# A change to a kernel

A Trainium2 kernel in Tile for eight cores. Each change is traced through the code before it is run; then its result is given, and at the end why.

## The inputs

From the reference program:

~~~python
kernel_name = 'mk_vit_tower_d1_tok_img2048_r4_a6f3b7'
~~~

The reference program's inputs, by name, type and shape, before any split over the cores:

~~~text
x: bfloat16 [16, 192, 64, 2]
L0_tok_log_dt: bfloat16 [192]
L0_tok_B_ri: bfloat16 [192, 64, 2]
L0_tok_inv_A_real: bfloat16 [192, 64]
L0_tok_A_imag: bfloat16 [192, 64]
L0_attn_weight_qkv: bfloat16 [3072, 512]
L0_attn_weight_proj: bfloat16 [512, 2048]
L0_ffn_router_weight: bfloat16 [64, 512]
L0_ffn_router_bias: bfloat16 [64]
L0_ffn_expert_bias: bfloat16 [64, 512]
~~~

## The kernel

This version passes the check below.

~~~python
import math
from contextlib import ExitStack
import ml_dtypes
import numpy as np
from concourse import mybir
from concourse.kernels.custom_comms.mesh import tile_mesh_alltoall_device, tile_mesh_allgather_device
F32 = mybir.dt.float32
I32 = mybir.dt.int32
I16 = mybir.dt.int16
BF16 = mybir.dt.bfloat16
ACT = mybir.ActivationFunctionType
ALU = mybir.AluOpType
AX = mybir.AxisListType
NCORE = 8
B, H, N, L = 16, 192, 64, 512
HL = H // NCORE
CB = B // NCORE
TOK = CB * H
NA = L // 128
NH, NKV, D = 16, 4, 128
E_ = 64
GROUPS = [list(range(8))]
TWO_PI = 2.0 * math.pi
SIN_SCALE = TWO_PI * (1.0 - 1e-6) / 65536.0
NEG = -1.0e30
EPS = 1e-5
def input_shard_spec():
    ax = ("core_a", "core_b", "hbm")
    return {
        "x": (None, ax, None, None),
        "L0_tok_log_dt": (ax,),
        "L0_tok_B_ri": (ax, None, None),
        "L0_tok_inv_A_real": (ax, None),
        "L0_tok_A_imag": (ax, None),
        "L0_attn_weight_qkv": (ax, None),
        "L0_attn_weight_proj": (None, ax),
    }
NW = HL * 128
NG = 2 * HL * NA
B1, B0 = 8, 16
HM = 16
NM = HM * (B1 + B0)
ND = (HL - HM) * 128
KF, KR = 100, 56
MAGIC = 12582912.0
MAGIC_TURN = MAGIC * 65536.0
def _tables():
    bf = ml_dtypes.bfloat16
    df = np.zeros((KF, NW + NG), np.float32)
    dr = np.zeros((KR, NM + NG + ND), np.float32)
    for h in range(HL):
        for piece in range(3):
            row = 32 * piece + h
            df[row, NG + h * 128 : NG + (h + 1) * 128] = np.arange(128) - 64
            for g in range(2):
                o = g * HL * NA + h * NA
                df[row, o : o + NA] = 128.0 * np.arange(NA) + 64
        for piece in range(2):
            row = 32 * piece + h
            if h < HM:
                dr[row, h * B1 : (h + 1) * B1] = B0 * np.arange(B1)
                o = HM * B1 + h * B0
                dr[row, o : o + B0] = np.arange(B0)
            else:
                o = NM + NG + (h - HM) * 128
                dr[row, o : o + 128] = np.arange(128)
            for g in range(2):
                o = g * HL * NA + h * NA
                dr[row, NM + o : NM + o + NA] = 128.0 * np.arange(NA)
    df[96, NG:] = 1.0
    df[97, : HL * NA] = 1.0
    df[98, HL * NA : NG] = 1.0
    df[99, NG:] = 1.0
    off = np.zeros((128, 128), np.float32)
    q = 16384.0
    off[96, 0::2] = q
    off[97, 0::2], off[97, 1::2] = q, -q
    off[98, :] = 2 * q
    off[99] = MAGIC
    swap = np.zeros((128, 128), np.float32)
    swap[np.arange(128), np.arange(128) ^ 1] = 1.0
    ident = np.eye(128, dtype=np.float32)
    i = np.arange(128)
    mask0 = np.where(i[None, :] <= i[:, None], 0.0, NEG)
    mask1 = np.where(np.arange(64)[None, :] <= (i % 64)[:, None], 0.0, NEG)
    consts = np.concatenate([ident, off, swap, mask0, mask1], axis=1)
    return df.astype(bf), dr.astype(bf), consts.astype(bf)
def kernel(tc, ins, outs):
    nc = tc.nc
    out = outs[0]
    df_np, dr_np, consts_np = _tables()
    df_d = nc.inline_tensor(df_np)
    dr_d = nc.inline_tensor(dr_np)
    consts_d = nc.inline_tensor(consts_np)
    x, log_dt, B_ri = ins["x"], ins["L0_tok_log_dt"], ins["L0_tok_B_ri"]
    invA, A_im = ins["L0_tok_inv_A_real"], ins["L0_tok_A_imag"]
    wqkv, wproj = ins["L0_attn_weight_qkv"], ins["L0_attn_weight_proj"]
    wr, rb, eb = ins["L0_ffn_router_weight"], ins["L0_ffn_router_bias"], ins["L0_ffn_expert_bias"]
    V, G, A, T = nc.vector, nc.gpsimd, nc.scalar, nc.tensor
    with ExitStack() as st:
        const = st.enter_context(tc.tile_pool(name="const", bufs=1))
        big = st.enter_context(tc.tile_pool(name="big", bufs=1))
        psum = st.enter_context(tc.psum_pool(name="psum", bufs=1))
        ssm_cm = tc.tile_pool(name="ssm", bufs=1)
        ssm = ssm_cm.__enter__()
        def ps(shape, dt, tag, name):
            return psum.tile(shape, dt, tag=tag, bufs={"q": 3, "s": 2, "t": 1, "o": 2}[tag], name=name)
        aim_b = ssm.tile([HL, N], BF16, name="aim_b")
        inv_b = ssm.tile([HL, N], BF16, name="inv_b")
        ldt_b = ssm.tile([HL, 1], BF16, name="ldt_b")
        bri = ssm.tile([HL, N, 2], BF16, name="bri")
        cst = const.tile([128, 576], BF16, name="cst")
        df = ssm.tile([KF, NW + NG], BF16, name="df")
        dr = ssm.tile([KR, NM + NG + ND], BF16, name="dr")
        xin = ssm.tile([128, 3, N * 2], BF16, name="xin")
        wq_nat = ssm.tile([128, 3, 512], BF16, name="wq_nat")
        wp_nat = const.tile([128, 4, 256], BF16, name="wp_nat")
        wr_nat = const.tile([E_, 512], BF16, name="wr_nat")
        rb_t = const.tile([1, E_], BF16, name="rb_t")
        eb_t = const.tile([E_ + 1, 512], BF16, name="eb_t")
        nc.sync.dma_start(out=inv_b[:], in_=invA[:, :])
        A.dma_start(out=ldt_b[:], in_=log_dt[:].unsqueeze(1))
        nc.sync.dma_start(out=aim_b[:], in_=A_im[:, :])
        A.dma_start(out=cst[:, 0:256], in_=consts_d[:, 0:256])
        nc.sync.dma_start(out=dr[:], in_=dr_d[:, :])
        A.dma_start(out=bri[:], in_=B_ri[:, :, :])
        nc.sync.dma_start(out=df[:, 0:1216], in_=df_d[:, 0:1216])
        nc.sync.dma_start(out=wq_nat[:], in_=wqkv[:, :].rearrange("(j p) f -> p j f", p=128))
        nc.sync.dma_start(
            out=xin[:],
            in_=x[:, :, :, :].rearrange("c h n r -> (c h) (n r)").rearrange("(j p) f -> p j f", p=128),
        )
        nc.sync.dma_start(out=df[:, 1216:], in_=df_d[:, 1216:])
        nc.sync.dma_start(out=cst[:, 256:], in_=consts_d[:, 256:])
        nc.sync.dma_start(out=wp_nat[:], in_=wproj[:, :].rearrange("(m p) e -> p m e", p=128))
        nc.sync.dma_start(out=wr_nat[:], in_=wr[:, :])
        nc.sync.dma_start(out=rb_t[:], in_=rb[:].unsqueeze(0))
        nc.sync.dma_start(out=eb_t[0:E_], in_=eb[:, :])
        ident = cst[:, 0:128]
        swap = cst[:, 256:384]
        mask0 = cst[:, 384:512]
        mask1 = cst[:, 512:576]
        epst = const.tile([128, 1], F32, name="epst")
        G.memset(epst[:], EPS)
        lr = ssm.tile([KR, 128], BF16, name="lr")
        G.memset(lr[:], 0.0)
        onesd = const.tile([128, 128], BF16, name="onesd")
        G.memset(onesd[:], 1.0 / L)
        ones = const.tile([1, 128], BF16, name="ones")
        G.memset(ones[:], 1.0)
        order = tc.manual_schedule(
            engines={mybir.EngineType.PE, mybir.EngineType.DVE, mybir.EngineType.Activation, mybir.EngineType.Pool}
        )
        order.__enter__()
        warm = ssm.tile([1, 1], F32, name="warm")
        A.activation(warm[:], epst[0:1], ACT.Exp)
        P2 = [HL, N, 2]
        def flat(t):
            return t.rearrange("h n r -> h (n r)")
        def two(ap):
            return ap.unsqueeze(2).broadcast_to(P2)
        dt = ssm.tile([HL, 1], F32, name="dt")
        A.activation(dt[:], ldt_b[:], ACT.Exp)
        eA = ssm.tile(P2, F32, name="eA")
        A.activation(eA[:], two(inv_b[:]), ACT.Exp)
        par = ssm.tile([HL, 5, N, 2], BF16, name="par")
        V.tensor_copy(par[:, 0], ldt_b[:].unsqueeze(2).broadcast_to(P2))
        V.tensor_copy(par[:, 1], two(inv_b[:]))
        V.tensor_copy(par[:, 2, :, 0], aim_b[:])
        V.tensor_scalar(par[:, 2, :, 1], aim_b[:], -1.0, None, op0=ALU.mult)
        lf = ssm.tile([128, 128], BF16, name="lf")
        V.tensor_copy(lf[:], cst[:, 128:256])
        f, fr, re = (ssm.tile(P2, F32, name=n) for n in ("f", "fr", "re"))
        V.tensor_scalar(re[:], eA[:], dt[:], -1.0, op0=ALU.mult, op1=ALU.mult)
        V.tensor_scalar(f[:], two(aim_b[:]), dt[:], 65536.0 / TWO_PI, op0=ALU.mult, op1=ALU.mult)
        rrem = ssm.tile(P2, F32, name="rrem")
        G.tensor_copy(lr[0:HL], flat(re[:]))
        G.tensor_tensor(flat(rrem[:]), flat(re[:]), lr[0:HL], op=ALU.subtract)
        G.tensor_copy(lr[32 : 32 + HL], flat(rrem[:]))
        G.tensor_copy(par[:, 3], two(bri[:, :, 0]))
        G.tensor_copy(par[:, 4, :, 0], bri[:, :, 1])
        G.tensor_scalar(par[:, 4, :, 1], bri[:, :, 1], -1.0, 1.0, op0=ALU.mult, op1=ALU.mult)
        V.tensor_scalar(fr[:], f[:], MAGIC_TURN, MAGIC_TURN, op0=ALU.add, op1=ALU.subtract)
        V.tensor_tensor(fr[:], f[:], fr[:], op=ALU.subtract)
        rem = fr
        for piece in range(3):
            view = lf[32 * piece : 32 * piece + HL, :]
            V.tensor_copy(view, flat(rem[:]))
            if piece < 2:
                nxt = ssm.tile(P2, F32, name=f"rem{piece}")
                V.tensor_tensor(flat(nxt[:]), flat(rem[:]), view, op=ALU.subtract)
                rem = nxt
        prT = ps([128, 5, HL], BF16, "o", "prT")
        for j in range(5):
            T.transpose(prT[:, j], flat(par[:, j]), ident[:HL, :HL])
        def small(name, k=1, dtp=F32):
            return ssm.tile([128, k, HL] if k > 1 else [128, HL], dtp, name=name)
        dtT, eAT, pT = small("dtT"), small("eAT"), small("pT", 3)
        A.activation(dtT[:], prT[:, 0], ACT.Exp)
        A.activation(eAT[:], prT[:, 1], ACT.Exp)
        V.tensor_copy(pT[:], prT[:, 2:5])
        aimT, bT = pT[:, 0], pT[:, 1:3]
        yi = small("yi", 2, I32)
        reT = small("reT")
        V.tensor_tensor(reT[:], eAT[:], dtT[:], op=ALU.mult)
        V.scalar_tensor_tensor(yi[:, 0], aimT, 65536.0 / TWO_PI, dtT[:], op0=ALU.mult, op1=ALU.mult)
        V.scalar_tensor_tensor(yi[:, 1], aimT, 32768.0 / TWO_PI, dtT[:], op0=ALU.mult, op1=ALU.mult)
        th = small("th")
        A.activation(th[:], reT[:], ACT.Tanh, scale=-0.5)
        den, a2 = small("den"), small("a2")
        G.tensor_tensor(den[:], eAT[:], eAT[:], op=ALU.mult)
        G.tensor_tensor(a2[:], aimT, aimT, op=ALU.mult)
        G.tensor_tensor(den[:], den[:], a2[:], op=ALU.add)
        mm = ssm.tile([128, NM], F32, name="mm")
        gmag = ssm.tile([128, NG], F32, name="gmag")
        mag = ssm.tile([128, HL, B1, B0], BF16, name="mag")
        magf = mag[:].rearrange("p h b c -> p (h b c)")
        for o, n, dst in (
            (0, NM, mm[:]),
            (NM, NG, gmag[:]),
            (NM + NG, 512, magf[:, HM * 128 : HM * 128 + 512]),
            (NM + NG + 512, 512, magf[:, HM * 128 + 512 :]),
        ):
            pr = ps([128, 512], F32, "q", "pr")
            T.matmul(pr[:, :n], lr[:], dr[:, o : o + n], start=True, stop=True)
            A.activation(dst, pr[:, :n], ACT.Exp)
        m1 = mm[:, 0 : HM * B1].rearrange("p (h b) -> p h b", h=HM)
        m0 = mm[:, HM * B1 :].rearrange("p (h b) -> p h b", h=HM)
        for i in range(4):
            hs = slice(4 * i, 4 * i + 4)
            G.tensor_tensor(
                mag[:, hs],
                m1[:, hs].unsqueeze(3).broadcast_to([128, 4, B1, B0]),
                m0[:, hs].unsqueeze(2).broadcast_to([128, 4, B1, B0]),
                op=ALU.mult,
            )
        def low16(ap):
            return ap.bitcast(I16)[..., ::2]
        sn = ssm.tile([128, NW], BF16, name="sn")
        wst = ssm.tile([128, NW], BF16, name="wst")
        def phase(o, n):
            pf = ps([128, 512], F32, "s", "pf")
            T.matmul(pf[:, :n], lf[0:KF, :], df[:, o : o + n], start=True, stop=True)
            return pf
        def sine(i):
            pf = phase(NG + i * 512, 512)
            A.activation(sn[:, i * 512 : (i + 1) * 512], low16(pf[:]), ACT.Sin, scale=SIN_SCALE)
        def weight(eng, i):
            s = slice(i * 512, (i + 1) * 512)
            eng.tensor_tensor(wst[:, s], magf[:, s], sn[:, s], op=ALU.mult)
        pfg = phase(0, NG)
        ti = ssm.tile([128, NG], I32, name="ti")
        V.tensor_copy(ti[:], pfg[:, :NG])
        A.preload_act_table(ACT.Sin)
        syh = small("syh", 2)
        A.activation(
            syh[:].rearrange("p k h -> p (k h)"),
            low16(yi[:].rearrange("p k h -> p (k h)")),
            ACT.Sin,
            scale=SIN_SCALE,
        )
        gsin = ssm.tile([128, NG], F32, name="gsin")
        A.activation(gsin[:], low16(ti[:]), ACT.Sin, scale=SIN_SCALE)
        sine(0)
        wq_mine = ssm.tile([128, NA, 384], BF16, name="wq_mine")
        for half in range(2):
            tp = ps([128, 2, 512], BF16, "t", "tp")
            for k in range(2):
                for j in range(3):
                    a = half * 2 + k
                    T.transpose(tp[:, k, j * 128 : (j + 1) * 128], wq_nat[:, j, a * 128 : (a + 1) * 128], ident)
            V.tensor_copy(wq_mine[:, half * 2 : half * 2 + 2], tp[:, :, 0:384])
        wqT = big.tile([128, NCORE, NA, 384], BF16, name="wqT")
        tile_mesh_allgather_device(
            tc,
            wqT[:].rearrange("p r a e -> p r (a e)"),
            wq_mine[:].rearrange("p a e -> p (a e)"),
            "R p f -> S p R f",
            replica_groups=GROUPS,
        )
        sine(1)
        cT = [ssm.tile([128, B, HL], BF16, name=f"cs{r}") for r in range(2)]
        ct = ps([128, 3, 128], BF16, "o", "ct")
        for j in range(3):
            T.transpose(ct[:, j, :], xin[:, j], ident)
        A.copy(cT[0][:].rearrange("p c h -> p (c h)"), ct[:].rearrange("p j q -> p (j q)"))
        weight(G, 0)
        weight(G, 1)
        ct1 = ps([128, B, HL], F32, "o", "ct1")
        T.matmul(ct1[:], swap, cT[0][:], start=True, stop=True)
        for i in range(2, 6):
            sine(i)
            if i == 3:
                A.copy(cT[1][:], ct1[:])
        A.preload_act_table_set("natural_log_exp_and_others")
        p, s2, t0 = small("p"), small("s2"), small("t0")
        sy, sh = syh[:, 0], syh[:, 1]
        V.tensor_scalar(p[:], th[:], 1.0, None, op0=ALU.add)
        V.scalar_tensor_tensor(den[:], th[:], 1.0, den[:], op0=ALU.subtract, op1=ALU.mult)
        V.reciprocal(den[:], den[:])
        def b2(ap):
            return ap.unsqueeze(1).broadcast_to([128, 2, HL])
        e1 = small("e1", 2)
        ma, mb, pp, bb, qq = small("ma", 2), small("mb", 2), small("pp", 2), small("bb", 2), small("qq", 2)
        V.scalar_tensor_tensor(bb[:], bT, 2.0, b2(den[:]), op0=ALU.mult, op1=ALU.mult)
        V.scalar_tensor_tensor(s2[:], sh, 2.0, sh, op0=ALU.mult, op1=ALU.mult)
        V.tensor_tensor(e1[:, 1], p[:], sy, op=ALU.mult)
        V.tensor_tensor(t0[:], s2[:], p[:], op=ALU.mult)
        gs = ssm.tile([128, 2, HL, NA], F32, name="gs")
        V.tensor_tensor(gs[:].rearrange("p g h a -> p (g h a)"), gmag[:], gsin[:], op=ALU.mult)
        V.scalar_tensor_tensor(e1[:, 0], th[:], 2.0, t0[:], op0=ALU.mult, op1=ALU.subtract)
        V.tensor_tensor(ma[:], e1[:], b2(eAT[:]), op=ALU.mult)
        V.tensor_tensor(mb[:], e1[:], b2(aimT), op=ALU.mult)
        V.tensor_tensor(pp[:, 0], ma[:, 0], mb[:, 1], op=ALU.subtract)
        V.tensor_tensor(pp[:, 1], mb[:, 0], ma[:, 1], op=ALU.add)
        V.tensor_tensor(ma[:], pp[:], b2(bb[:, 0]), op=ALU.mult)
        V.tensor_tensor(mb[:], pp[:], b2(bb[:, 1]), op=ALU.mult)
        V.tensor_tensor(qq[:, 0], ma[:, 0], mb[:, 1], op=ALU.subtract)
        V.tensor_tensor(qq[:, 1], mb[:, 0], ma[:, 1], op=ALU.add)
        xr = ssm.tile([128, 2, HL, NA], F32, name="xr")
        xi = ssm.tile([128, 2, HL, NA], F32, name="xi")
        g12 = ssm.tile([128, 2, HL, NA], F32, name="g12")
        for dst, k in ((xr, 0), (xi, 1)):
            V.tensor_tensor(
                dst[:],
                gs[:],
                qq[:, k].unsqueeze(1).unsqueeze(3).broadcast_to([128, 2, HL, NA]),
                op=ALU.mult,
            )
        V.tensor_tensor(g12[:, 0], xr[:, 0], xi[:, 1], op=ALU.add)
        V.tensor_tensor(g12[:, 1], xr[:, 1], xi[:, 0], op=ALU.subtract)
        u = ssm.tile([128, 2, HL, NA, B], BF16, name="u")
        def outer(eng, hg, r):
            hs = slice(hg * 8, hg * 8 + 8)
            cv = cT[r][:, :, hs].rearrange("p c h -> p h c").unsqueeze(2).broadcast_to([128, 8, NA, B])
            gv = g12[:, r, hs].unsqueeze(3).broadcast_to([128, 8, NA, B])
            eng.tensor_tensor(u[:, r, hs], cv, gv, op=ALU.mult)
        snd_h = big.tile([128, B, NA, HL], BF16, name="snd_h")
        snd_x = big.tile([128, B, NA, HL], BF16, name="snd_x")
        sq = ssm.tile([128, 3, B, NA, 8], BF16, name="sq")
        def ssm_heads(hg):
            kp = ps([128, 8, NA, B], F32, "o", "kp")
            for h8 in range(8):
                h = hg * 8 + h8
                for r in range(2):
                    T.matmul(
                        kp[:, h8].rearrange("p a c -> p (a c)"),
                        wst[:, h * 128 : (h + 1) * 128],
                        u[:, r, h].rearrange("p a c -> p (a c)"),
                        start=r == 0,
                        stop=r == 1,
                    )
            hv = snd_h[:, :, :, hg * 8 : hg * 8 + 8]
            A.copy(hv.rearrange("p c a h -> p a c h"), kp[:].rearrange("p h a c -> p a c h"))
            if hg < 2:
                A.activation(sq[:, hg].rearrange("p c a h -> p a c h"), kp[:].rearrange("p h a c -> p a c h"), ACT.Square)
            else:
                V.tensor_tensor(sq[:, hg], hv, hv, op=ALU.mult)
            return hv
        def norm_stats(hg, hv):
            stt = ps([128, 2, B, 8], F32, "q", "stt")
            for k, src in enumerate((hv, sq[:, hg])):
                for a in range(NA):
                    T.matmul(stt[:, k], onesd[:], src[:, :, a], start=a == 0, stop=a == NA - 1)
            m2, mub, var, rstd = (
                ssm.tile([128, B, 8], d, tag=n, bufs=2, name=n) for n, d in (("m2", F32), ("mub", BF16), ("var", F32), ("rstd", BF16))
            )
            A.activation(m2[:], stt[:, 0], ACT.Square)
            V.tensor_copy(mub[:], stt[:, 0])
            V.tensor_tensor(var[:], stt[:, 1], m2[:], op=ALU.subtract)
            A.activation(var[:], var[:], ACT.Ln, bias=epst[:])
            A.activation(rstd[:], var[:], ACT.Exp, scale=-0.5)
            xv = snd_x[:, :, :, hg * 8 : hg * 8 + 8]
            V.tensor_tensor(xv, hv, mub[:].unsqueeze(2).broadcast_to([128, B, NA, 8]), op=ALU.subtract)
            return xv, rstd
        def normalise(xv, rstd):
            V.tensor_tensor(xv, xv, rstd[:].unsqueeze(2).broadcast_to([128, B, NA, 8]), op=ALU.mult)
        outer(V, 0, 0)
        outer(G, 0, 1)
        outer(G, 2, 0)
        weight(V, 2)
        outer(V, 1, 0)
        outer(V, 1, 1)
        weight(V, 3)
        h0 = ssm_heads(0)
        outer(V, 2, 1)
        weight(V, 4)
        weight(V, 5)
        h1 = ssm_heads(1)
        n0 = norm_stats(0, h0)
        normalise(*n0)
        h2 = ssm_heads(2)
        n1 = norm_stats(1, h1)
        normalise(*n1)
        n2 = norm_stats(2, h2)
        normalise(*n2)
        G.memset(eb_t[E_ : E_ + 1], 1.0)
        zero = const.tile([128, 3 * E_], BF16, name="zero")
        G.memset(zero[:], 0.0)
        pb, p1s = [[], []], []
        for i in range(2):
            for c in range(CB):
                t = const.tile([128, 4, 64], BF16, name=f"pb{c}{i}")
                G.memset(t[:], 0.0)
                pb[c].append(t)
        for g in range(NKV):
            t = const.tile([128, 2, CB, 192], BF16, name=f"p1_{g}")
            G.memset(t[:, :, 1, 0:64], 0.0)
            p1s.append(t)
        rx = big.tile([128, NCORE, CB, NA, HL], BF16, name="rx")
        rh = big.tile([128, NCORE, CB, NA, HL], BF16, name="rh")
        for src, dst in ((snd_x, rx), (snd_h, rh)):
            tile_mesh_alltoall_device(
                tc,
                dst[:].rearrange("p s c a h -> p s (c a h)"),
                src[:].rearrange("p (s c) a h -> p s (c a h)", c=CB),
                replica_groups=GROUPS,
            )
        wp_mine = big.tile([128, 2, 576], BF16, name="wp_mine")
        tp = ps([128, 2, 512], BF16, "t", "tp2")
        for k in range(2):
            for m in range(4):
                T.transpose(tp[:, k, m * 128 : (m + 1) * 128], wp_nat[:, m, k * 128 : (k + 1) * 128], ident)
        V.tensor_copy(wp_mine[:, :, 0:512], tp[:])
        wsum = const.tile([E_, 1], F32, name="wsum")
        V.tensor_reduce(wsum[:], wr_nat[:], axis=AX.X, op=ALU.add)
        wrc = const.tile([E_, 512], BF16, name="wrc")
        V.tensor_scalar(wsum[:], wsum[:], -1.0 / L, None, op0=ALU.mult)
        V.tensor_scalar(wrc[:], wr_nat[:], wsum[:], None, op0=ALU.add)
        wrT = const.tile([128, NA, E_], BF16, name="wrT")
        tp = ps([128, NA, E_], BF16, "t", "tp3")
        for a in range(NA):
            T.transpose(tp[:, a, :], wrc[:, a * 128 : (a + 1) * 128], ident[:E_, :E_])
        V.tensor_copy(wrT[:], tp[:])
        rp = ps([128, 2, E_], F32, "o", "rp")
        for k in range(2):
            for m in range(4):
                T.matmul(rp[:, k], wp_nat[:, m, k * 128 : (k + 1) * 128], wrT[:, m], start=m == 0, stop=m == 3)
        A.copy(wp_mine[:, :, 512:576], rp[:])
        rbp = ps([128, E_], F32, "o", "rbp")
        T.matmul(rbp[:], ones[:], rb_t[:], start=True, stop=True)
        rbb = const.tile([128, E_], F32, name="rbb")
        A.copy(rbb[:], rbp[:])
        wpT = big.tile([128, NCORE, 2, 576], BF16, name="wpT")
        tile_mesh_allgather_device(
            tc,
            wpT[:].rearrange("p r k e -> p r (k e)"),
            wp_mine[:].rearrange("p k e -> p (k e)"),
            "R p f -> S p R f",
            replica_groups=GROUPS,
        )
        ssm_cm.__exit__(None, None, None)
        sb = st.enter_context(tc.tile_pool(name="sb", bufs=2, reuse_waits="tile"))
        xT = big.tile([128, NA, TOK], BF16, name="xT")
        hT = big.tile([128, NA, TOK], BF16, name="hT")
        def by_token(dst, src):
            for o, n, c, r, h in ((0, 192, 0, 0, 0), (256, 120, 1, 0, 0), (376, 8, 1, 5, 0), (192, 16, 1, 5, 8), (208, 48, 1, 6, 0)):
                if n < HL:
                    G.tensor_copy(dst[:, :, o : o + n], src[:, r, c, :, h : h + n])
                else:
                    G.tensor_copy(
                        dst[:, :, o : o + n].rearrange("p a (r h) -> p a r h", h=HL),
                        src[:, r : r + n // HL, c].rearrange("p r a h -> p a r h"),
                    )
        scale = 1.0 / math.sqrt(D)
        oT = big.tile([128, NH, TOK], BF16, name="oT")
        vs = []
        def project_v():
            for t in range(3):
                vp = ps([128, NKV, D], F32, "q", "vp")
                for a in range(NA):
                    T.matmul(vp[:], xT[:, a, t * 128 : (t + 1) * 128], wqT[:, 1::2, a, 256:384], start=a == 0, stop=a == NA - 1)
                vt = const.tile([128, NKV, D], BF16, name=f"v{t}")
                A.copy(vt[:], vp[:])
                vs.append(vt)
        qkv = []
        for g in range(NKV):
            q0 = const.tile([128, 4, CB, 128], BF16, name=f"q0_{g}")
            q1 = const.tile([128, CB, 4, 64], BF16, name=f"q1_{g}")
            kt = const.tile([128, TOK], BF16, name=f"kt_{g}")
            qkv.append((q0, q1, kt))
        def project(g, i):
            q0, q1, kt = qkv[g]
            blk = g * 6 + i
            pp = ps([128, TOK], F32, "q", "qkp")
            for a in range(NA):
                T.matmul(
                    pp[:].rearrange("p (c r h) -> p c r h", c=CB, r=NCORE),
                    wqT[:, blk // 3, a, (blk % 3) * 128 : (blk % 3 + 1) * 128],
                    rx[:, :, :, a].rearrange("p r c h -> p c r h"),
                    start=a == 0,
                    stop=a == NA - 1,
                )
            v = pp[:].rearrange("p (c s) -> p c s", c=CB)
            lo, hi = v[:, :, 0:128], v[:, :, 128:192]
            if i == 4:
                V.tensor_copy(kt[:].rearrange("p (k s) -> p k s", k=3)[:, 0:3:2], lo)
                V.tensor_copy(kt[:, 128:256].rearrange("p (c s) -> p c s", c=CB), hi)
            else:
                V.tensor_scalar(q0[:, i], lo, scale, None, op0=ALU.mult)
                A.mul(q1[:, :, i], hi, scale)
        def scores(g, c):
            q0, q1, kt = qkv[g]
            kc = kt[:, c * 192 : c * 192 + 192]
            ko, mo = (0, 128) if c == 0 else (64, 0)
            s0 = ps([128, 4, 128], F32, "s", "s0")
            T.matmul(s0[:], ident, mask0.unsqueeze(1).broadcast_to([128, 4, 128]), start=True, stop=False)
            for i in range(4):
                T.matmul(s0[:, i], q0[:, i, c], kc[:, ko : ko + 128], start=False, stop=i == 3)
            s1_ = ps([128, 2, 192], F32, "s", "s1_")
            T.matmul(
                s1_[:, :, mo : mo + 64], ident, mask1.unsqueeze(1).broadcast_to([128, 2, 64]),
                start=True, stop=False, skip_group_check=True,
            )
            for i in range(2):
                T.matmul(
                    s1_[:, i], q1[:, c, 2 * i : 2 * i + 2].rearrange("p i s -> p (i s)"), kc,
                    start=False, stop=i == 1, skip_group_check=True,
                )
            nm = sb.tile([128, 6], F32, tag="nm", bufs=3, name="nm")
            V.tensor_reduce(nm[:, 0:4], s0[:], axis=AX.X, op=ALU.max, negate=True)
            V.tensor_reduce(nm[:, 4:6], s1_[:], axis=AX.X, op=ALU.max, negate=True)
            return s0, s1_, nm
        def exps(g, c, st):
            s0, s1_, nm = st
            p1 = p1s[g]
            ss = sb.tile([128, 6], F32, tag="ss", bufs=3, name="ss")
            p0 = sb.tile([128, 4, 128], BF16, tag="p0", bufs=3, name="p0")
            for i in range(4):
                A.activation(p0[:, i], s0[:, i], ACT.Exp, bias=nm[:, i : i + 1], accum_out=ss[:, i : i + 1])
            for i in range(2):
                A.activation(p1[:, i, c], s1_[:, i], ACT.Exp, bias=nm[:, 4 + i : 5 + i], accum_out=ss[:, 4 + i : 5 + i])
            return p0, ss
        def scaled(g, c, pst):
            p0, ss = pst
            p1 = p1s[g]
            rs = sb.tile([128, 6], F32, tag="rs6", bufs=3, name="rs6")
            V.reciprocal(rs[:, 0:4], ss[:, 0:4])
            for i in range(4):
                if i < 2:
                    V.tensor_scalar(p0[:, i], p0[:, i], rs[:, i : i + 1], None, op0=ALU.mult)
                else:
                    G.tensor_scalar(p0[:, i], p0[:, i], rs[:, i : i + 1], 1.0, op0=ALU.mult, op1=ALU.mult)
            V.reciprocal(rs[:, 4:6], ss[:, 4:6])
            for i in range(2):
                V.tensor_scalar(p1[:, i, c], p1[:, i, c], rs[:, 4 + i : 5 + i], None, op0=ALU.mult)
        def transposed(g, c, pst):
            p0, p1f = pst[0], p1s[g][:].rearrange("p i c t -> p i (c t)")
            pt = ps([128, 1024], BF16, "t", "pt")
            for i in range(4):
                T.transpose(pt[:, i * 128 : (i + 1) * 128], p0[:, i], ident)
            ko = 0 if c == 0 else 256
            for i in range(2):
                T.transpose(pt[:, 512 + i * 128 : 640 + i * 128], p1f[:, i, ko : ko + 128], ident)
            for i in range(2):
                T.transpose(pt[:, 768 + i * 128 : 896 + i * 128], p1f[:, i, 128:256], ident)
            pts = sb.tile([128, 768], BF16, tag="pts", bufs=3, name="pts")
            V.tensor_copy(pts[:], pt[:, 0:768])
            rows = slice(64 * c, 64 * c + 64)
            A.copy(pb[c][g % 2][rows], pt[rows, 768:1024].rearrange("p (i s) -> p i s", i=4))
            return pts
        def values(g, c, pts):
            og = oT[:, 4 * g : 4 * g + 4]
            op = ps([128, 4, 128], F32, "o", "op")
            T.matmul(op[:].rearrange("p i s -> p (i s)"), vs[2 * c][:, g], pts[:, 0:512], start=True, stop=True)
            A.copy(og[:, :, 256 * c : 256 * c + 128], op[:])
            op1 = ps([128, 4, 64], F32, "o", "op1")
            T.matmul(op1[:], vs[1][:, g], pb[c][g % 2][:], start=True, stop=False)
            T.matmul(op1[:], vs[2 * c][:, g], pts[:, 512:768].rearrange("p (i s) -> p i s", i=4), start=False, stop=True)
            V.tensor_copy(og[:, :, 128 + 64 * c : 192 + 64 * c], op1[:])
        every_all = big.tile([128, 3, NCORE, 512], BF16, name="every_all")
        lgs = []
        accs = {}
        def proj(t, heads, first=False):
            ts = slice(t * 128, (t + 1) * 128)
            if first:
                if not lgs:
                    lgs.append(ps([128, 3, E_], F32, "q", "lg"))
                    T.matmul(lgs[0][:].rearrange("p t e -> p (t e)"), ident, zero[:], start=True, stop=False, skip_group_check=True)
                accs[t] = ps([128, 512], F32, "q", "acc")
            acc, lg = accs[t], lgs[0][:, t]
            if first:
                for a in range(NA):
                    T.matmul(lg, hT[:, a, ts], wrT[:, a], start=False, stop=False, skip_group_check=True)
                    T.matmul(acc[:, a * 128 : (a + 1) * 128], hT[:, a, ts], ident, start=a == 0, stop=False)
            for k in heads:
                T.matmul(acc[:], oT[:, k, ts], wpT[:, k // 2, k % 2, 0:512], start=False, stop=k == NH - 1)
                T.matmul(
                    lg, oT[:, k, ts], wpT[:, k // 2, k % 2, 512:576], start=False, stop=k == NH - 1, skip_group_check=True
                )
        def ffn(t):
            acc, lg = accs[t], lgs[0][:, t]
            w = lambda shape, name, dtp=F32: sb.tile(shape, dtp, tag=name, name=name)
            st6, mv, rs = w([128, 6], "st6"), w([128, 2], "mv"), w([128, 1], "rs")
            V.bn_stats(st6[:], acc[:])
            V.bn_aggr(mv[:], st6[:])
            A.activation(rs[:], mv[:, 1:2], ACT.Ln, bias=epst[:])
            A.activation(rs[:], rs[:], ACT.Exp, scale=-0.5)
            yield
            lo, t8 = w([128, E_], "lo"), w([128, 8], "t8")
            V.scalar_tensor_tensor(lo[:], lg, rs[:], rbb[:], op0=ALU.mult, op1=ALU.add)
            V.max(t8[:], lo[:])
            nmx, e, z, e8, sk = w([128, 1], "nmx"), w([128, E_], "e"), w([128, 1], "z"), w([128, 8], "e8"), w([128, 1], "sk")
            V.tensor_scalar(nmx[:], t8[:, 0:1], -1.0, None, op0=ALU.mult)
            A.activation(e[:], lo[:], ACT.Exp, bias=nmx[:], accum_out=z[:])
            A.activation(e8[:], t8[:], ACT.Exp, bias=nmx[:], accum_out=sk[:])
            mr = w([128, E_], "mr")
            V.match_replace(mr[:], t8[:], lo[:], -3.0e38)
            yield
            rz, rsS, al = w([128, 1], "rz"), w([128, 1], "rsS"), w([128, 1], "al")
            wf, wt = w([128, E_], "wf"), w([128, E_ + 1], "wt", BF16)
            V.reciprocal(rz[:], z[:])
            V.scalar_tensor_tensor(wf[:], mr[:], -2.9e38, e[:], op0=ALU.is_lt, op1=ALU.mult)
            V.tensor_scalar(wt[:, 0:E_], wf[:], rz[:], None, op0=ALU.mult)
            V.scalar_tensor_tensor(rsS[:], sk[:], rz[:], rs[:], op0=ALU.mult, op1=ALU.mult)
            V.scalar_tensor_tensor(wt[:, E_ : E_ + 1], rsS[:], -1.0, mv[:, 0:1], op0=ALU.mult, op1=ALU.mult)
            wp_ = ps([E_ + 1, 128], BF16, "t", "wp_")
            T.transpose(wp_[:], wt[:], ident)
            yield
            V.tensor_scalar(al[:], rsS[:], 1.0, None, op0=ALU.add)
            wT = w([E_ + 1, 128], "wT", BF16)
            V.tensor_copy(wT[:], wp_[:])
            pe = ps([128, 512], F32, "o", "pe")
            T.matmul(pe[:], wT[:], eb_t[:], start=True, stop=True)
            base = w([128, 512], "base")
            A.activation(base[:], acc[:], ACT.Copy, scale=al[:])
            yield
            mine = sb.tile([128, 512], BF16, tag="mine", bufs=3, name="mine")
            V.tensor_tensor(mine[:], pe[:], base[:], op=ALU.add)
            every = every_all[:, t]
            tile_mesh_allgather_device(tc, every, mine[:], "R p f -> S p R f", replica_groups=GROUPS)
            ov = out[:, :, :].rearrange("(r c) h l -> c h r l", c=CB)
            if t == 0:
                nc.sync.dma_start(out=ov[0, 0:128], in_=every)
            elif t == 2:
                nc.sync.dma_start(out=ov[1, 0:128], in_=every)
            else:
                nc.sync.dma_start(out=ov[0, 128:192], in_=every[0:64])
                A.dma_start(out=ov[1, 128:192], in_=every[64:128])
        def drain(gen):
            for _ in gen:
                pass
        by_token(xT, rx)
        for i in (4, 0, 1, 2, 3):
            project(0, i)
        fill0 = None
        for g in range(NKV):
            st_ = scores(g, 0)
            pst = exps(g, 0, st_)
            if g + 1 < NKV:
                for i in (4, 0, 1):
                    project(g + 1, i)
                if g == 0:
                    project_v()
                    by_token(hT, rh)
                scaled(g, 0, pst)
                project(g + 1, 2)
                pts = transposed(g, 0, pst)
                project(g + 1, 3)
                values(g, 0, pts)
            else:
                proj(0, range(0, 12), first=True)
                scaled(g, 0, pst)
                st_ = scores(0, 1)
                pts = transposed(g, 0, pst)
                pst = exps(0, 1, st_)
                proj(1, (), first=True)
                values(g, 0, pts)
                proj(0, range(12, 16))
        f0 = ffn(0)
        next(f0)
        for g in range(NKV):
            scaled(g, 1, pst)
            next(f0, None)
            if g + 1 < NKV:
                st_ = scores(g + 1, 1)
            pts = transposed(g, 1, pst)
            if g + 1 < NKV:
                pst = exps(g + 1, 1, st_)
            next(f0, None)
            if g == 3:
                drain(f0)
                proj(2, (), first=True)
            if g > 0:
                proj(1, range(4 * g - 4, 4 * g))
            values(g, 1, pts)
        proj(1, range(12, 16))
        f1 = ffn(1)
        next(f1)
        proj(2, range(0, 16))
        drain(f1)
        drain(ffn(2))
        order.__exit__(None, None, None)
~~~

## The check

Each version is built for the chip and then run in the instruction-level simulator with its race detector on. The run must end, and the outputs must be finite and agree with the reference within bounds. A version can fail by a data race, a semaphore race, a deadlock, NaN or inf, wrong values, a read of memory that it has not written, or a refusal by the build. The simulator fills memory that was never written with NaN and refuses most reads of bytes that still belong to an earlier tile. Tile gives a tile its slot at its first write; tiles of one tag take their slots in the order in which the code first writes them, while other ready work may be reordered; a deadlock over slots is found when the kernel is built. The race detector takes semaphore waits and drains, with what follows from them, as order. Queue order serves between TensorE's matmuls and transposes, except in the row-tile case below; on another engine it does not order a compute instruction's write after an earlier compute instruction's read, whatever the distance. It also counts as data races, when nothing orders them, two engines on one PSUM bank and 32-partition quadrant, reads included; two matmuls from different row tiles of one tiling mode into one bank and quadrant; and two Pool instructions in which different Q7 cores both read or both write the same 16 partitions, the cores being counted from each operand's start partition. A wait on an engine's compute instruction covers its earlier compute instructions. Most reads of SBUF or PSUM bytes last written under another tensor's name are refused, padding included.

## Change 1, to the kernel above

~~~diff
--- before.py
+++ after.py
@@ -499,53 +499,63 @@
             else:
                 V.tensor_scalar(q0[:, i], lo, scale, None, op0=ALU.mult)
                 A.mul(q1[:, :, i], hi, scale)
-        def scores(g, c):
-            q0, q1, kt = qkv[g]
-            kc = kt[:, c * 192 : c * 192 + 192]
-            ko, mo = (0, 128) if c == 0 else (64, 0)
-            s0 = ps([128, 4, 128], F32, "s", "s0")
-            T.matmul(s0[:], ident, mask0.unsqueeze(1).broadcast_to([128, 4, 128]), start=True, stop=False)
-            for i in range(4):
-                T.matmul(s0[:, i], q0[:, i, c], kc[:, ko : ko + 128], start=False, stop=i == 3)
-            s1_ = ps([128, 2, 192], F32, "s", "s1_")
-            T.matmul(
-                s1_[:, :, mo : mo + 64], ident, mask1.unsqueeze(1).broadcast_to([128, 2, 64]),
-                start=True, stop=False, skip_group_check=True,
-            )
-            for i in range(2):
+        class Soft:
+            def __init__(self, g, c):
+                self.g, self.c = g, c
+                self.nm = sb.tile([128, 6], F32, tag="nm", bufs=3, name="nm")
+                self.ss = sb.tile([128, 6], F32, tag="ss", bufs=3, name="ss")
+                self.rs = sb.tile([128, 6], F32, tag="rs6", bufs=3, name="rs6")
+                self.p0 = sb.tile([128, 4, 128], BF16, tag="p0", bufs=3, name="p0")
+            def scores0(self):
+                q0, _, kt = qkv[self.g]
+                ko = self.c * 192 + (0 if self.c == 0 else 64)
+                s0 = self.s0 = ps([128, 4, 128], F32, "s", "s0")
+                T.matmul(s0[:], ident, mask0.unsqueeze(1).broadcast_to([128, 4, 128]), start=True, stop=False)
+                for i in range(4):
+                    T.matmul(s0[:, i], q0[:, i, self.c], kt[:, ko : ko + 128], start=False, stop=i == 3)
+                V.tensor_reduce(self.nm[:, 0:4], s0[:], axis=AX.X, op=ALU.max, negate=True)
+            def scores1(self):
+                _, q1, kt = qkv[self.g]
+                c = self.c
+                mo = 128 if c == 0 else 0
+                s1_ = self.s1 = ps([128, 2, 192], F32, "s", "s1_")
                 T.matmul(
-                    s1_[:, i], q1[:, c, 2 * i : 2 * i + 2].rearrange("p i s -> p (i s)"), kc,
-                    start=False, stop=i == 1, skip_group_check=True,
+                    s1_[:, :, mo : mo + 64], ident, mask1.unsqueeze(1).broadcast_to([128, 2, 64]),
+                    start=True, stop=False, skip_group_check=True,
                 )
-            nm = sb.tile([128, 6], F32, tag="nm", bufs=3, name="nm")
-            V.tensor_reduce(nm[:, 0:4], s0[:], axis=AX.X, op=ALU.max, negate=True)
-            V.tensor_reduce(nm[:, 4:6], s1_[:], axis=AX.X, op=ALU.max, negate=True)
-            return s0, s1_, nm
-        def exps(g, c, st):
-            s0, s1_, nm = st
-            p1 = p1s[g]
-            ss = sb.tile([128, 6], F32, tag="ss", bufs=3, name="ss")
-            p0 = sb.tile([128, 4, 128], BF16, tag="p0", bufs=3, name="p0")
-            for i in range(4):
-                A.activation(p0[:, i], s0[:, i], ACT.Exp, bias=nm[:, i : i + 1], accum_out=ss[:, i : i + 1])
-            for i in range(2):
-                A.activation(p1[:, i, c], s1_[:, i], ACT.Exp, bias=nm[:, 4 + i : 5 + i], accum_out=ss[:, 4 + i : 5 + i])
-            return p0, ss
-        def scaled(g, c, pst):
-            p0, ss = pst
-            p1 = p1s[g]
-            rs = sb.tile([128, 6], F32, tag="rs6", bufs=3, name="rs6")
-            V.reciprocal(rs[:, 0:4], ss[:, 0:4])
-            for i in range(4):
-                if i < 2:
-                    V.tensor_scalar(p0[:, i], p0[:, i], rs[:, i : i + 1], None, op0=ALU.mult)
-                else:
-                    G.tensor_scalar(p0[:, i], p0[:, i], rs[:, i : i + 1], 1.0, op0=ALU.mult, op1=ALU.mult)
-            V.reciprocal(rs[:, 4:6], ss[:, 4:6])
-            for i in range(2):
-                V.tensor_scalar(p1[:, i, c], p1[:, i, c], rs[:, 4 + i : 5 + i], None, op0=ALU.mult)
-        def transposed(g, c, pst):
-            p0, p1f = pst[0], p1s[g][:].rearrange("p i c t -> p i (c t)")
+                for i in range(2):
+                    T.matmul(
+                        s1_[:, i], q1[:, c, 2 * i : 2 * i + 2].rearrange("p i s -> p (i s)"), kt[:, c * 192 : c * 192 + 192],
+                        start=False, stop=i == 1, skip_group_check=True,
+                    )
+                V.tensor_reduce(self.nm[:, 4:6], s1_[:], axis=AX.X, op=ALU.max, negate=True)
+            def exps0(self):
+                for i in range(4):
+                    A.activation(
+                        self.p0[:, i], self.s0[:, i], ACT.Exp, bias=self.nm[:, i : i + 1], accum_out=self.ss[:, i : i + 1]
+                    )
+            def exps1(self):
+                for i in range(2):
+                    A.activation(
+                        p1s[self.g][:, i, self.c], self.s1[:, i], ACT.Exp,
+                        bias=self.nm[:, 4 + i : 5 + i], accum_out=self.ss[:, 4 + i : 5 + i],
+                    )
+            def scale0(self):
+                p0, rs = self.p0, self.rs
+                V.reciprocal(rs[:, 0:4], self.ss[:, 0:4])
+                for i in range(4):
+                    if i < 2:
+                        V.tensor_scalar(p0[:, i], p0[:, i], rs[:, i : i + 1], None, op0=ALU.mult)
+                    else:
+                        G.tensor_scalar(p0[:, i], p0[:, i], rs[:, i : i + 1], 1.0, op0=ALU.mult, op1=ALU.mult)
+            def scale1(self):
+                p1, rs, c = p1s[self.g], self.rs, self.c
+                V.reciprocal(rs[:, 4:6], self.ss[:, 4:6])
+                for i in range(2):
+                    V.tensor_scalar(p1[:, i, c], p1[:, i, c], rs[:, 4 + i : 5 + i], None, op0=ALU.mult)
+        def transposed(sm, between=lambda: None):
+            g, c = sm.g, sm.c
+            p0, p1f = sm.p0, p1s[g][:].rearrange("p i c t -> p i (c t)")
             pt = ps([128, 1024], BF16, "t", "pt")
             for i in range(4):
                 T.transpose(pt[:, i * 128 : (i + 1) * 128], p0[:, i], ident)
@@ -556,6 +566,7 @@
                 T.transpose(pt[:, 768 + i * 128 : 896 + i * 128], p1f[:, i, 128:256], ident)
             pts = sb.tile([128, 768], BF16, tag="pts", bufs=3, name="pts")
             V.tensor_copy(pts[:], pt[:, 0:768])
+            between()
             rows = slice(64 * c, 64 * c + 64)
             A.copy(pb[c][g % 2][rows], pt[rows, 768:1024].rearrange("p (i s) -> p i s", i=4))
             return pts
@@ -614,9 +625,9 @@
             V.tensor_scalar(wt[:, 0:E_], wf[:], rz[:], None, op0=ALU.mult)
             V.scalar_tensor_tensor(rsS[:], sk[:], rz[:], rs[:], op0=ALU.mult, op1=ALU.mult)
             V.scalar_tensor_tensor(wt[:, E_ : E_ + 1], rsS[:], -1.0, mv[:, 0:1], op0=ALU.mult, op1=ALU.mult)
+            yield
             wp_ = ps([E_ + 1, 128], BF16, "t", "wp_")
             T.transpose(wp_[:], wt[:], ident)
-            yield
             V.tensor_scalar(al[:], rsS[:], 1.0, None, op0=ALU.add)
             wT = w([E_ + 1, 128], "wT", BF16)
             V.tensor_copy(wT[:], wp_[:])
@@ -636,58 +647,83 @@
                 nc.sync.dma_start(out=ov[1, 0:128], in_=every)
             else:
                 nc.sync.dma_start(out=ov[0, 128:192], in_=every[0:64])
-                A.dma_start(out=ov[1, 128:192], in_=every[64:128])
+                nc.sync.dma_start(out=ov[1, 128:192], in_=every[64:128])
         def drain(gen):
             for _ in gen:
                 pass
         by_token(xT, rx)
         for i in (4, 0, 1, 2, 3):
             project(0, i)
-        fill0 = None
         for g in range(NKV):
-            st_ = scores(g, 0)
-            pst = exps(g, 0, st_)
+            sm = Soft(g, 0)
+            sm.scores0()
+            sm.scores1()
+            sm.exps0()
+            sm.exps1()
             if g + 1 < NKV:
                 for i in (4, 0, 1):
                     project(g + 1, i)
                 if g == 0:
                     project_v()
                     by_token(hT, rh)
-                scaled(g, 0, pst)
+                sm.scale0()
+                sm.scale1()
                 project(g + 1, 2)
-                pts = transposed(g, 0, pst)
+                pts = transposed(sm)
                 project(g + 1, 3)
                 values(g, 0, pts)
+        proj(0, range(0, 8), first=True)
+        sm.scale0()
+        nxt = Soft(0, 1)
+        nxt.scores0()
+        sm.scale1()
+        nxt.scores1()
+        proj(0, range(8, 12))
+        pts = transposed(sm, nxt.exps0)
+        nxt.exps1()
+        proj(1, (), first=True)
+        values(3, 0, pts)
+        f0 = f1 = None
+        for g in range(NKV):
+            sm = nxt
+            if g == 3:
+                proj(2, (), first=True)
+            sm.scale0()
+            if g < 3:
+                nxt = Soft(g + 1, 1)
+                nxt.scores0()
+            sm.scale1()
+            if g < 3:
+                nxt.scores1()
+            pts = transposed(sm, nxt.exps0 if g < 3 else lambda: None)
+            if g < 3:
+                nxt.exps1()
+            if g == 0:
+                proj(0, range(12, 16))
+                f0 = ffn(0)
+                next(f0)
+            elif g == 1:
+                next(f0)
+                proj(1, range(0, 4))
+                next(f0)
+            elif g == 2:
+                next(f0)
+                proj(1, range(4, 8))
+                drain(f0)
             else:
-                proj(0, range(0, 12), first=True)
-                scaled(g, 0, pst)
-                st_ = scores(0, 1)
-                pts = transposed(g, 0, pst)
-                pst = exps(0, 1, st_)
-                proj(1, (), first=True)
-                values(g, 0, pts)
-                proj(0, range(12, 16))
-        f0 = ffn(0)
-        next(f0)
-        for g in range(NKV):
-            scaled(g, 1, pst)
-            next(f0, None)
-            if g + 1 < NKV:
-                st_ = scores(g + 1, 1)
-            pts = transposed(g, 1, pst)
-            if g + 1 < NKV:
-                pst = exps(g + 1, 1, st_)
-            next(f0, None)
-            if g == 3:
-                drain(f0)
-                proj(2, (), first=True)
-            if g > 0:
-                proj(1, range(4 * g - 4, 4 * g))
+                proj(1, range(8, 12))
+                proj(2, range(0, 4))
             values(g, 1, pts)
+        proj(2, range(4, 8))
         proj(1, range(12, 16))
-        f1 = ffn(1)
+        f1, f2 = ffn(1), ffn(2)
         next(f1)
-        proj(2, range(0, 16))
+        proj(2, range(8, 16))
+        next(f1)
+        next(f2)
+        next(f1)
+        next(f1)
+        next(f2)
         drain(f1)
-        drain(ffn(2))
+        drain(f2)
         order.__exit__(None, None, None)
~~~

### Trace

1. Hunks in the diff's order.
   - Hunk 1 replaces `scores`, `exps` and `scaled` with class `Soft`. Its methods are `scores0/1`, `exps0/1` and `scale0/1`. It touches sb tags nm, ss, rs6, p0 (3 slots each) and PSUM tag "s" (2 banks). `transposed` now takes `sm` and a hook `between`.
   - Hunk 2 puts `between()` between the V copy of `pt[:, 0:768]` and the A copy of `pt[rows, 768:1024]` (tag "t", 1 bank).
   - Hunk 3 moves one `yield` in `ffn` ahead of `wp_` (tag "t").
   - Hunk 4 moves a store of token tile 1 from the A queue to sync.
   - Hunk 5 rewrites the main schedule: order of `proj`, `ffn`, `values`; tags "q" (3), "o" (2), "t" (1).

2. Indices in `Soft`. The old key slice was `kc[:, ko:ko+128]` with kc starting at c*192 and ko 0 or 64. The new one is `ko = self.c * 192 + (0 if self.c == 0 else 64)`, giving 0:128 for c=0 and 256:384 for c=1. The old values were 0 and 192+64=256, so they are equal. `scores1` uses mo 128 or 0 and keys c*192 to c*192+192, as before. The s0 group begins with `start=True` over the full 512 columns and the rest accumulate. The s1_ group sets start over 64 of each 192 columns; this clears the whole bank's bits, so the other columns are overwritten and the mask columns added to. All values are kept.

3. Are names resolved? Methods use `sb`, `qkv`, `p1s`, `ps`, `ident`, `mask0`, which are locals of `kernel` and reach the methods as closures. `nxt` was a local for the remainder tiles earlier; nothing reads it later in that role. `nxt.exps0` is a bound method evaluated at the call, so a later rebinding of `nxt` does not alter it. Nothing calls the removed functions.

4. Slots of tags nm, ss, p0, rs6. `tile()` is called in the constructor, but the slot is taken at first write: nm by the reduce in `scores0`, ss and p0 by `exps0`, rs6 by `scale0`. Soft objects run (0,0),(1,0),(2,0),(3,0),(0,1)...(3,1), and each tag's first writes follow that order. At most two are live: during `scale1` of (3,0), nm of (0,1) is written. The fourth needs the first's readers, all issued long before. Three slots suffice.

5. Can tag "s" lock up? The PE writes s0(0,1) after proj(0,0..7). Its bank was that of s0(3,0), last read by `sm.exps0()`, emitted in the loop's trip g=3. s1_(0,1) takes s1_(3,0)'s bank, freed by `sm.exps1()` in the same trip. In trip g=0 of the second loop, s0(1,1) needs exps0(0,1), which ran inside `transposed(sm, nxt.exps0)` before the loop, and s1_(1,1) needs exps1(0,1), emitted just after it. The last trip allocates none. Every release is earlier in its engine's program order.

6. Does the hook form a cycle across engines? In trip g=1, the orders are:
   - V: scale0(1,1), reduce s0(2,1), scale1, reduce s1_(2,1), pts copy.
   - A: exps0(2,1), the pb copy, then exps1(2,1).
   - PE: s0 matmuls, s1_ matmuls, eight transposes.
   
   exps0 needs the first reduce; the pb copy needs the transposes; the transposes need scale0 and scale1, including Pool's two scalings. scale1(1,1) needs exps1(1,1) from trip 0. Nothing points forward. The V and A reads of `pt`'s one bank are on two engines, but both are accesses of one tile, and Tile serialises two engines in one bank.

7. Data in p1. For c=0, `transposed` reads p1f 128:256, which is c=0's 128:192 plus c=1's 0:64. The latter holds `G.memset(t[:, :, 1, 0:64], 0.0)`, so it is written. exps1(0,1) writes p1s[0] c=1 after the (0,0) transposes in trip 0 of the first loop. For g=3, exps1(3,1) comes in trip 2, after `transposed` of (3,0). Only rows 64c:64c+64 are copied into pb, so no contamination appears.

8. Is each head of oT written before `proj` reads it?
   - t=0 (tokens 0:128, c=0): heads 0..7 and 8..11 follow values(0..2, 0) in the first loop. Heads 12..15 are in trip g=0, after `values(3, 0, pts)`.
   - t=1 (128:256, both c): heads 0..3 in trip 1 after values(0,1); 4..7 in trip 2 after values(1,1); 8..11 in trip 3 after values(2,1); 12..15 after the loop, after values(3,1).
   - t=2 (256:384): 0..3 in trip 3; 4..7 and 8..15 after the loop.
   
   Each head appears once per t: 8+4+4, 4+4+4+4, 4+4+8. `stop=k == NH - 1` falls last each time.

9. Tag "q", three banks. After project's tiles come lg, acc0, acc1: three live. acc2 is first written in trip 3 by `proj(2, (), first=True)`, and needs acc0 released. acc0's last read is the `base` activation, emitted in trip 2 by `next(f0)`. base needs al (V, just before it in the generator), with nothing from trip 3. It closes there. lg persists to the end, and V's reads of one t slice against PE writes of another share a tile and bank, so Tile orders them. The only `start=True` in lg's bank is the zero matmul, so no later one clears its bits.

10. Generator counts. `ffn` has four yields. f0: one next in trip 0, two in trip 1, one in trip 2, then drain issues mine and the gather. f1: four nexts, then drain. f2: two nexts, and drain does the rest. No StopIteration can escape a bare `next`.

11. Tag "t". In trip 1 f0 stops at wt; in trip 2 `wp_` follows pt(2,1), whose readers (pts copy, pb copy) are already emitted. wT's copy frees it before pt(3,1). At the end wp_ of f1 precedes that of f2, with f1's wT copy between. No lock.

12. Tag "o". In trip 2 pe takes the slot of op(1,1); `drain(f0)` emits mine, pe's last reader, before `values(2, 1, pts)`. op(2,1) and op1(2,1) find releases already emitted. At the end f1's mine precedes f2's pe.

13. f1 and f2 interleave on two-slot tags (st6, mv, rs, lo, base...). Per tag the first writes run f0, f1, f2, so f2 takes f0's slot, and f0 was drained in trip 2. No third live tile exists. mine has three slots.

14. Pool: the scalings of `p0[:, 2]` and `p0[:, 3]` start at partition 0 over all 128, so each Q7 core stays on its own 16 partitions. All operands are SBUF; Pool gets nothing in PSUM.

15. Does the sync store lose its order? It reads `every[64:128]`, a tile written by the gather, and Tile supplies the dependency on any issuing engine. The Trainium skill states that DMAs issued from different engines share the same 16 DMA engines. The two stores hit different DRAM rows. The t=1 and t=2 gathers are closer together now, with separate sources and slices of `every_all`; the body of the gather is not printed.

16. Forecast: no fault was met on any traced path. The riskiest access is acc2's first write in trip 3 on the bank of acc0, closed by `next(f0)` in trip 2, which emits the base read. The remaining doubt is the unprinted gather with two calls close together. The version is expected to pass.

Verdict before the run: it passes the check (chance of passing: 88 in 100).

### Result

The version passed the check.

## Why change 1 passed

A near version deadlocked:

~~~text
concourse.bass_interp.DeadlockException: Deadlock detected!
Tile pt_1157 (needed by I-1158, InstMatmult from kernel.py::561) is waiting for a slot of tag 't' of pool 'psum' (bufs=1); all of that tag's slots are held by wp__1124.
If the tiles on a line above must be live at the same time, raise bufs= for their tag or give some of them another tag.
Core 0, ins I-1159, InstMatmult from kernel.py::561 deadlocked waiting for instruction I-1158, InstMatmult from kernel.py::561 to start in instruction I-1159
Core 0, ins I-1160, InstMatmult from kernel.py::561 deadlocked waiting for instruction I-1159, InstMatmult from kernel.py::561 to start in instruction I-1160
[cut]
~~~

From that version to this one:

~~~diff
--- before.py
+++ after.py
@@ -626,7 +626,7 @@
             V.scalar_tensor_tensor(rsS[:], sk[:], rz[:], rs[:], op0=ALU.mult, op1=ALU.mult)
             V.scalar_tensor_tensor(wt[:, E_ : E_ + 1], rsS[:], -1.0, mv[:, 0:1], op0=ALU.mult, op1=ALU.mult)
+            yield
             wp_ = ps([E_ + 1, 128], BF16, "t", "wp_")
             T.transpose(wp_[:], wt[:], ident)
-            yield
             V.tensor_scalar(al[:], rsS[:], 1.0, None, op0=ALU.add)
             wT = w([E_ + 1, 128], "wT", BF16)
~~~

The weakest place is PSUM tag "t", with one bank shared by `pt` and `wp_`. PE, DVE, Activation and Pool run in the written order under `tc.manual_schedule`, so the last reader of each "t" tile must not stand, in its engine's order, behind an instruction that needs the next one.

In this version the second `next(f0)` of trip 1 stops at the `yield` before `wp_ = ps(...)`. In trip 2 `transposed` writes and reads `pt` first. Then `next(f0)` emits `T.transpose(wp_[:], wt[:], ident)` and its only reader `V.tensor_copy(wT[:], wp_[:])` in one piece, so the bank is free before trip 3's `pt`.

In the near version the `yield` came after that transpose. Trip 1 left `wp_` written, with its copy to `wT` still to come in trip 2, after `V.tensor_copy(pts[:], pt[:, 0:768])`. That copy needs `pt`, and `pt` needs the bank. The message says so: `pt_1157` waits for tag 't' (bufs=1), held by `wp__1124`. By the code this is trip 2's `pt`; the message names no trip.

The starting kernel also yielded after the transpose, but its `next(f0, None)` after `scaled(g, 1, pst)` emitted the `wT` copy before the next `transposed`. The rule comes from the code and the message.

On a chip. No chip run of this version is shown, and a pass in the simulator leaves that open.

The trace in hindsight. Step 11 decided it: f0 stops at `wt` in trip 1, `wp_` follows `pt` of (2,1), and the `wT` copy precedes `pt` of (3,1). Step 10's count of four yields and of the `next` calls supports it and holds on recount, as do step 8's head sums of 16 per token tile and step 9's three "q" tiles.

False: step 1, "Hunk 5 rewrites the main schedule". The diff has four hunks; the store's move and the schedule are both in the fourth. No conclusion hung on it.

Step 15 left open two gathers close together, whose body is not printed; the run met no fault there in the simulator.

To carry over. When generator stages are interleaved with a fixed engine order, check at each `yield` that no tile of a one-slot PSUM tag is left written with its reader still to come, while another tile of that tag is written before the generator resumes.
